# A change to a kernel

A Trainium2 kernel in raw Bass. Each change is traced through the code before it is run; then its result is given, and at the end why.

## The inputs

The reference program's inputs, by name, type and shape:

~~~text
x: float32 [32, 32, 128]
ctx_1024: float32 [32, 257, 128]
L0_xattn_wq: float32 [128, 128]
L0_xattn_bq: float32 [128]
L0_xattn_wk: float32 [128, 128]
L0_xattn_bk: float32 [128]
L0_xattn_wv: float32 [128, 128]
L0_xattn_bv: float32 [128]
L0_xattn_wo: float32 [128, 128]
L0_xattn_bo: float32 [128]
L0_attn_WA: float32 [128, 128]
L0_attn_WB: float32 [128, 128]
L0_attn_WAf: float32 [128, 128]
L0_attn_WBf: float32 [128, 128]
L0_attn_w1: float32 [1, 128]
L0_attn_w2: float32 [1, 128]
L0_attn_b: float32 [1]
L0_attn_Wc: float32 [1, 128]
L0_ffn_gate_kernel: float32 [128, 8]
L0_ffn_w0: float32 [8, 128, 512]
L0_ffn_w1: float32 [8, 128, 512]
L0_ffn_wo: float32 [8, 512, 128]
~~~

## The kernel

This version passes the check below. Parts that the changes do not touch are left out, as marked.

~~~python
from contextlib import ExitStack
import concourse.bass as bass
from concourse import mybir
F32 = mybir.dt.float32
F32R = mybir.dt.float32r
BF16 = mybir.dt.bfloat16
I32 = mybir.dt.int32
U32 = mybir.dt.uint32
ALU = mybir.AluOpType
ACT = mybir.ActivationFunctionType
AX = mybir.AxisListType
B, SQ, D = 32, 32, 128
SKV = 257
KEYS = 256
H, HD = 16, 8
G, J = 4, 4
TOK = B * SQ
NT = TOK // 128
BPT = 128 // SQ
E, F, FC = 8, 512, 4
HALF = TOK // 2
HT = NT // 2
TOPK = 2
SLOT_TILES = (TOPK * TOK + E * 127) // 128
SLOT_BUFS = 6
TABLE_ROWS = TOPK * TOK
ROW = D + 2
EPS = 1e-5
Q_SCALE = float(HD) ** -0.5
# ... lines 30 to 35 stand in the diff
            return stack.enter_context(nc.sbuf_tensor(name, shape, dt))
        def sem(name):
            return stack.enter_context(nc.semaphore(name))
        x_tok = sb("x_tok", [128, NT, D])
        x1_tok = sb("x1_tok", [128, NT, D])
        x2_tok = sb("x2_tok", [128, NT, D])
        w_sb = sb("w_sb", [128, 6 * D])
        vec_sb = sb("vec_sb", [128, 6])
        row_sb = sb("row_sb", [128, 1, D])
        gate_sb = sb("gate_sb", [128, E])
        last_sb = sb("last_sb", [128, B])
# ... lines 47 to 52 stand in the diff
        norm_tok = sb("norm_tok", [128, NT, D])
        norm_ft = sb("norm_ft", [128, TOK])
        stats = sb("stats", [128, NT, 6])
        mean_var = sb("mean_var", [128, NT, 2])
        var_eps = sb("var_eps", [128, NT])
        minus_half = sb("minus_half", [128, NT])
        rstd = sb("rstd", [128, NT])
        minus_mean = sb("minus_mean", [128, HT])
        shift = sb("shift", [128, HT])
        q_ft = sb("q_ft", [128, TOK])
        qbd_sb = [sb(f"qbd_sb{n}", [128, BPT, J, SQ]) for n in range(2)]
        k_last = sb("k_last", [128, B])
        v_last = sb("v_last", [128, B])
        ctx_sb = [sb(f"ctx_sb{n}", [128, BPT, KEYS]) for n in range(CTX_BUFS)]
# ... lines 67 to 90 left out
        before = sb("before", [128, 128], BF16)
        ones = sb("ones", [128, 128], BF16)
        expert_before = sb("expert_before", [128, E, E])
        tile_starts = sb("tile_starts", [128, E])
        tile_no = sb("tile_no", [128, SLOT_TILES])
# ... lines 96 to 104 left out
        row_back = sb("row_back", [128, 2, TOPK, NT])
        slot_nos = sb("slot_nos", [128, 128])
# ... lines 107 to 113 left out
        rows_tok = sb("rows_tok", [128, NT, TOPK, ROW])
        empty_row = sb("empty_row", [128, ROW])
# ... lines 116 to 127 left out
        bank = [stack.enter_context(nc.psum_tensor(f"bank{n}", [128, 512], F32)) for n in range(8)]
        s_bank = bank[0:4]
        pt_bank = bank[4:6]
        kv_bank = bank[6]
        o_bank = bank[7]
        x_in = [sem(f"x_in{n}") for n in range(2)]
        w_in, vec_in, row_in, gate_in, last_in = (
            sem(n) for n in ("w_in", "vec_in", "row_in", "gate_in", "last_in"))
        ctx_in = [sem(f"ctx_in{n}") for n in range(CTX_BUFS)]
        expert_in, table_stored, out_started = (sem(n) for n in ("expert_in", "table_stored", "out_started"))
        slot_in = [sem(f"slot_in{n}") for n in range(SLOT_BUFS)]
        out_done = sem("out_done")
        kv_done, k_ready, k_last_ready, v_ready, qbd_ready = (
            sem(n) for n in ("kv_done", "k_ready", "k_last_ready", "v_ready", "qbd_ready"))
        scores_done, max_ready, probs_ready, pt_done, pt0_ready, pt1_ready = (
            sem(n) for n in ("scores_done", "max_ready", "probs_ready", "pt_done", "pt0_ready", "pt1_ready"))
        last_kept, pv_done, o_masked_ready, o_half_ready, o_added = (
            sem(n) for n in ("last_kept", "pv_done", "o_masked_ready", "o_half_ready", "o_added"))
        masks_ready, scales_ready, scale_rows_ready, spread_done, spread_read, att_ready = (
            sem(n) for n in ("masks_ready", "scales_ready", "scale_rows_ready", "spread_done", "spread_read", "att_ready"))
        slot_turned, slot_ft_ready, gate_half_done, up_half_done, silu_ready, hid_ready = (
            sem(n) for n in ("slot_turned", "slot_ft_ready", "gate_half_done", "up_half_done",
                             "silu_ready", "hid_ready"))
        meta_kept = sem("meta_kept")
        gate_w_ready, up_w_ready, y_done, y_ready = (
            sem(n) for n in ("gate_w_ready", "up_w_ready", "y_done", "y_ready"))
# ... lines 154 to 165 stand in the diff
        logits_done, top_ready, top_w_ready, chosen_ready, ranks_done = (
            sem(n) for n in ("logits_done", "top_ready", "top_w_ready", "chosen_ready", "ranks_done"))
        empty_ready, twin_ready, tile_expert_ready, x2_ready = (
            sem(n) for n in ("empty_ready", "twin_ready", "tile_expert_ready", "x2_ready"))
        in_tile_ready, row_in_tile_ready, at_slot_ready, slot_row_done, slot_row_ready = (
            sem(n) for n in ("in_tile_ready", "row_in_tile_ready", "at_slot_ready", "slot_row_done", "slot_row_ready"))
        block = stack.enter_context(nc.Block())
        def tile(t):
            return slice(t * 128, (t + 1) * 128)
        def half(n):
            return slice(n * HALF, (n + 1) * HALF)
        def half_tiles(n):
            return slice(n * HT, (n + 1) * HT)
        def half_batches(n):
# ... lines 180 to 196 stand in the diff
            sp.wait_ge(empty_ready, 1)
            sp.dma_start(table[TABLE_ROWS:TABLE_ROWS + 1, :], empty_row[0:1, :]).then_inc(table_stored, 16)
            sp.dma_start(w01_sb[:, 0, :, :], w01[0]).then_inc(expert_in, 16)
            sp.dma_start(wo_sb[:, 0, :, :], wo[0]).then_inc(expert_in, 16)
            for i in range(1, B // BPT):
                if i >= CTX_BUFS:
                    sp.wait_ge(kv_done, BPT * (i - CTX_BUFS + 1))
                    sp.dma_start(ctx_sb[i % CTX_BUFS][:], ctx_keys[:, BPT * i:BPT * (i + 1), :]
                                 ).then_inc(ctx_in[i % CTX_BUFS], 16)
                sp.dma_start(w01_sb[:, i, :, :], w01[i]).then_inc(expert_in, 16)
                sp.dma_start(wo_sb[:, i, :, :], wo[i]).then_inc(expert_in, 16)
            sp.wait_ge(x2_ready, 2)
            sp.dma_start(out.rearrange("(t p) d -> p t d", p=128), x2_tok[:]).then_inc(out_started, 16)
            for c in range(TOPK):
                if c == 1:
                    sp.wait_ge(twin_ready, 2)
                sp.wait_ge(top_w_ready, c + 1)
                sp.dma_start(table[TOK * c:TOK * (c + 1), :].rearrange("(t p) r -> p t r", p=128),
                             rows_tok[:, :, c, :]).then_inc(table_stored, 16)
            sp.wait_ge(out_done, 16 * SLOT_TILES)
        @block.gpsimd
        def _(pool):
            steps = [0]
            def own(ins):
                steps[0] += 1
                ins.then_inc(pool_step, 1)
                pool.wait_ge(pool_step, steps[0])
            def inverse_roots(nth):
                pool.wait_ge(var_ready, 2 * nth - 1)
                first = slice(0, HT)
                own(pool.tensor_tensor(rstd[:, first], var_eps[:, first], minus_half[:, first], ALU.pow))
                pool.tensor_tensor(shift[:], minus_mean[:], rstd[:, first], ALU.mult).then_inc(shift_ready, 1)
                pool.wait_ge(var_ready, 2 * nth)
# ... lines 230 to 237 stand in the diff
            own(pool.memset(head_block[:], 1.0))
            own(pool.affine_select(out=head_block[:], in_=head_block[:], compare_op=ALU.is_ge, fill=0.0,
# ... lines 240 to 274 stand in the diff
                    pool.tensor_copy(turn_gate[m][:, 0:D], ident[:])
                    pool.tensor_copy(turn_gate[m][:, D:D + 1], vec_sb[:, (V_W1, V_W2)[m]])
                pool.memset(turn_gate[2][:, D:D + 1], 0.0)
                pool.tensor_scalar(turn_gate[2][:, 0:D], ident[:], -1.0, None, ALU.mult).then_inc(turn_gate_ready, 1)
                pool.wait_ge(row_in, 16)
                for n in range(2):
                    pool.wait_ge(x_in[n], 16)
                pool.tensor_tensor(x1_tok[:], x_tok[:], row_sb[:, 0, :].unsqueeze(1).to_broadcast([128, NT, D]),
                                   ALU.add).then_inc(xbo_ready, 1)
            def last_key(b):
                if b >= K_BUFS:
                    pool.wait_ge(scores_done, G * (b - K_BUFS + 1))
                pool.tensor_copy(k_sb[b % K_BUFS][:, KEYS:SKV], k_last[:, b:b + 1]).then_inc(k_last_ready, 1)
# ... lines 288 to 293 stand in the diff
                                   head_mask[:].unsqueeze(1).unsqueeze(3).to_broadcast(shape), ALU.mult
                                   ).then_inc(qbd_ready, 1)
# ... lines 296 to 298 left out
            def add_heads(b):
                pool.wait_ge(o_masked_ready, b + 1)
                m, h = o_masked[b % 2], o_half[b % 2]
                pool.tensor_tensor(h[:], m[:, 0:2, :], m[:, 2:4, :], ALU.add).then_inc(o_half_ready, 1)
                pool.wait_ge(o_half_ready, b + 1)
                pool.tensor_tensor(o_ft[:, SQ * b:SQ * (b + 1)], h[:, 0, :], h[:, 1, :], ALU.add).then_inc(o_added, 1)
            def spread_scales(i):
# ... lines 306 to 308 left out
                shape = [128, 2 * BPT * G, SQ]
                pool.tensor_tensor(scale_rows[:].rearrange("p s k g q -> p (s k g) q"),
# ... lines 311 to 349 stand in the diff
                                        bass.IndirectOffsetOnAxis(slot_row[:, s:s + 1], 0)
                                        ).then_inc(slot_in[s % SLOT_BUFS], 16)
            pool.wait_ge(in_tile_ready, 1)
            ne = [128, TOPK, NT, SLOT_TILES]
# ... lines 354 to 357 left out
            pool.wait_ge(table_stored, 16 * (TOPK + 1))
# ... lines 359 to 362 left out
            for s in range(SLOT_TILES):
# ... lines 364 to 368 left out
                pool.indirect_dma_start(
                    out, bass.IndirectOffsetOnAxis(y_tok[s % 2][:], 0), y_sb[s % 2][:], None,
                    bounds_check=last_token, oob_is_err=False, compute_op=ALU.add).then_inc(out_done, 16)
# ... lines 372 to 376 left out
        def _(act):
            def normalise(nth, src, dst):
                act.wait_ge(shift_ready, nth)
                for t in range(HT):
                    last = act.activation(dst[:, t, :], src[:, t, :], ACT.Identity, scale=rstd[:, t:t + 1],
                                          bias=shift[:, t:t + 1])
                last.then_inc(normed[0], 1)
# ... lines 384 to 397 stand in the diff
                    act.wait_ge(scores_done, G * (b - K_BUFS + 1))
                act.activation(k_sb[b % K_BUFS][:, 0:KEYS], kv_bank[:, 0:KEYS], ACT.Identity,
                               bias=vec_sb[:, V_BK]).then_inc(k_ready, 1)
            def softmax(b):
# ... lines 402 to 404 left out
                for g in range(G):
                    act.wait_ge(max_ready, G * b + g + 1)
                    act.activation(p_sb[b % 2][:, g, :], s_bank[g][:, 0:SKV], ACT.Exp, bias=neg_max[b % 2][:, g:g + 1],
                                   accum_out=sum_last[:, 0, b, g:g + 1]).then_inc(probs_ready, 1)
            def turned(b):
                act.wait_ge(pt_done, 2 * (b + 1))
                if b >= 2:
# ... lines 412 to 417 stand in the diff
                if b >= 2:
# ... lines 419 to 426 stand in the diff
                               ACT.Copy).then_inc(xf_ready, 1)
            for n in range(2):
                act.wait_ge(mix_turned, n + 1)
                for m in range(2):
                    gate_columns = bank[(6, 4)[n] + m][:, 0:2 * (D + 1)].rearrange("p (t c) -> p t c", c=D + 1)[:, :, D]
# ... lines 432 to 439 stand in the diff
                               scale=1.0 - 2.0 * c).then_inc(top_w_ready, 1)
            act.activation(table_loader[:], minus_half[:, 0:1], ACT.Silu)
            def slot_features(s):
# ... lines 443 to 445 left out
                act.activation(slot_ft[s % 2][:], bank[7][:, 0:128], ACT.Copy).then_inc(slot_ft_ready, 1)
            def gate_weights(s):
# ... lines 448 to 450 left out
                act.activation(w01_now[s % 2][:, 0, :], w01_sb[:, bass.ds(expert, 1), 0, :].rearrange("p e f -> p (e f)"),
                               ACT.Copy).then_inc(gate_w_ready, 1)
            act.wait_ge(expert_in, 32 * E)
# ... lines 454 to 466 left out
        def _(pe):
            def keep_clock_up(products, free_bank):
                for _ in range(products):
                    pe.matmul(free_bank[:], ident[:], w_sb[:, 0:512], start=True, stop=True)
            def turn(nth, n, src, dst):
                pe.wait_ge(normed[n], nth)
# ... lines 473 to 482 stand in the diff
                else:
# ... lines 484 to 490 stand in the diff
                    last = pe.matmul(kv_bank[:, KEYS + 128 * t:KEYS + 128 * (t + 1)], ctx[:, k, tile(t)],
                                     w_sb[:, W_V], start=True, stop=True)
                last.then_inc(kv_done, 1)
            def scores(b):
                pe.wait_ge(k_ready, b + 1)
# ... lines 496 to 504 stand in the diff
                              k_sb[b % K_BUFS][rows, :], start=True, stop=True).then_inc(scores_done, 1)
            def turn_probs(b):
# ... lines 507 to 513 left out
            def spread(i):
                pe.wait_ge(scale_rows_ready, i + 1)
                for g in range(G):
                    last = pe.matmul(o_bank[SQ * g:SQ * (g + 1), 128:128 + 2 * 128], head_rows[:].rearrange("p j d -> p (j d)"),
                                     scale_rows[:, :, :, g, :], start=True, stop=True)
                last.then_inc(spread_done, 1)
            def weigh_values(b):
# ... lines 521 to 528 stand in the diff
                    for t in range(2):
                        last = pe.matmul(o_bank[SQ * g:SQ * (g + 1), 0:128], v_sb[b % V_BUFS][:, t, SQ * g:SQ * (g + 1)],
                                         pt_sb[b % 2][:, t, tile(g)], start=(t == 0), stop=(t == 1))
# ... lines 532 to 546 stand in the diff
                    scores(b + 1)
# ... lines 548 to 553 stand in the diff
            def output_product(n):
                pe.wait_ge(att_ready, HT * (n + 1))
                for t in range(HT):
                    last = pe.matmul(bank[2 + n][:, tile(t)], att_ft[:, tile(HT * n + t)], w_sb[:, W_O],
                                     start=True, stop=True)
                last.then_inc(wo_done, 1)
            output_product(0)
            pe.wait_ge(o_masked_ready, B)
            spread(NT - 1)
# ... lines 563 to 571 stand in the diff
            pe.wait_ge(turn_gate_ready, 1)
            for n in range(2):
# ... lines 574 to 576 left out
                for t in range(HT):
                    b = slice(BPT * (HT * n + t), BPT * (HT * n + t + 1))
                    tokens = (xf_ft[:, b, :].rearrange("p b q -> p (b q)"), xb_ft[:, b, :].rearrange("p b q -> p (b q)"),
                              norm_ft[:, tile(HT * n + t)])
                    for m in range(3):
                        last = pe.matmul(mixed(n, t), tokens[m], turn_gate[m][:], start=(m == 0), stop=(m == 2))
                last.then_inc(mix_turned, 1)
# ... lines 584 to 592 stand in the diff
                last.then_inc(logits_done, 1)
            pe.wait_ge(chosen_ready, 1)
            pe.wait_ge(consts_ready, 10)
# ... lines 596 to 614 left out
            def turn_slots(s):
# ... lines 616 to 618 left out
                pe.transpose(bank[7][:, 0:128], slot_sb[s % SLOT_BUFS][:, 0:D], ident[:]).then_inc(slot_turned, 1)
# ... lines 620 to 639 left out
            pe.wait_ge(expert_in, 32 * E)
# ... lines 641 to 656 left out
        def _(dve):
            steps = [0]
            def own(ins):
                steps[0] += 1
                ins.then_inc(dve_step, 1)
                dve.wait_ge(dve_step, steps[0])
            def statistics(n, src):
                for t in range(HT * n, HT * (n + 1)):
                    last = dve.bn_stats(stats[:, t, :], src[:, t, :])
                own(last)
                for t in range(HT * n, HT * (n + 1)):
                    last = dve.bn_aggr(mean_var[:, t, :], stats[:, t, :])
                own(last)
                if n == 0:
                    dve.tensor_scalar(minus_mean[:], mean_var[:, 0:HT, 0], -1.0, None, ALU.mult)
                dve.tensor_scalar(var_eps[:, half_tiles(n)], mean_var[:, half_tiles(n), 1], EPS, None, ALU.add
                                  ).then_inc(var_ready, 1)
            def normalise(nth, src, dst):
                dve.wait_ge(rstd_ready, nth)
                for t in range(HT, NT):
                    last = dve.tensor_scalar(dst[:, t, :], src[:, t, :], mean_var[:, t, 0:1],
                                             rstd[:, t:t + 1], ALU.subtract, ALU.mult)
                last.then_inc(normed[1], 1)
# ... lines 680 to 701 stand in the diff
                    dve.tensor_reduce(neg_max[b % 2][:, g:g + 1], s_bank[g][:, 0:SKV], AX.X, ALU.max,
                                      negate=True).then_inc(max_ready, 1)
            def values(b):
# ... lines 705 to 707 left out
                dve.tensor_copy(v_sb[b % V_BUFS][:].rearrange("p t d -> p (t d)"), kv_bank[:, KEYS:512]).then_inc(v_ready, 1)
            def turned(b):
# ... lines 710 to 712 left out
                dve.tensor_copy(pt_sb[b % 2][:, 0, :], pt_bank[0][:]).then_inc(pt0_ready, 1)
            def take_output(b):
                dve.wait_ge(pv_done, b + 1)
                if b >= BPT and b % BPT == 0:
# ... lines 717 to 722 stand in the diff
            def scale_tile(i):
                dve.wait_ge(last_kept, BPT * (i + 1))
# ... lines 725 to 730 left out
            def finish_tile(i):
                dve.wait_ge(spread_done, i + 1)
                dve.wait_ge(kl_ready, 1)
                shape = [128, BPT, SQ]
# ... lines 735 to 737 left out
                dve.wait_ge(o_added, BPT * (i + 1))
                dve.tensor_tensor(keys_part[:], o_bank[:, 128:256], o_ft[:, tile(i)], ALU.mult).then_inc(spread_read, 1)
                dve.wait_ge(spread_read, i + 1)
                dve.scalar_tensor_tensor(out=att_ft[:, tile(i)], in0=last_part[:], scalar=vec_sb[:, V_BV],
                                         in1=keys_part[:], op0=ALU.add, op1=ALU.add).then_inc(att_ready, 1)
            values(0)
            for b in range(B + 3):
                if b >= 3:
                    take_output(b - 3)
                    if b - 3 >= BPT and (b - 3) % BPT == 0:
                        finish_tile((b - 3) // BPT - 1)
                if b < B:
# ... lines 750 to 755 stand in the diff
                    scale_tile(b // BPT - 1)
            finish_tile(NT - 1)
            dve.wait_ge(xbo_ready, 1)
            for n in range(2):
                dve.wait_ge(wo_done, n + 1)
# ... lines 761 to 768 stand in the diff
                                bank[2 + n][:].rearrange("p (b q) -> p b q", q=SQ)[:, :, 1:SQ]).then_inc(xb_ready, 1)
            for n in range(2):
                dve.wait_ge(gamma_ready, n + 1)
                dve.wait_ge(u_x1_ready, n + 1)
                for t in range(HT):
                    last = dve.scalar_tensor_tensor(out=x2_tok[:, HT * n + t, :], in0=mixed(n, t)[:, 0:D],
                                                    scalar=gamma[:, HT * n + t:HT * n + t + 1],
                                                    in1=u_x1[:, HT * n + t, :], op0=ALU.mult, op1=ALU.add)
# ... lines 777 to 784 stand in the diff
                for t in range(HT * n, HT * (n + 1)):
                    last = dve.max(top[:, t, :], logits[:, t % HT, :])
                own(last)
                dve.tensor_tensor(top_d[:, half_tiles(n)], top[:, half_tiles(n), 0], top[:, half_tiles(n), 1],
                                  ALU.subtract).then_inc(top_ready, 1)
# ... lines 790 to 792 left out
            dve.wait_ge(consts_ready, 10)
# ... lines 794 to 798 left out
            dve.tensor_tensor(chosen[:], pick[:, 0, :, :], pick[:, 1, :, :], ALU.add).then_inc(chosen_ready, 1)
# ... lines 800 to 818 left out
            dve.tensor_tensor(in_tile[:], slot_tile[:].unsqueeze(3).to_broadcast(ne),
                              tile_no[:].unsqueeze(1).unsqueeze(1).to_broadcast(ne), ALU.is_equal).then_inc(in_tile_ready, 1)
            for c in range(TOPK):
                shape = [128, NT, 128]
                dve.tensor_tensor(at_slot[:, NT * c:NT * (c + 1), :], slot_in_tile[:, c, :].unsqueeze(2).to_broadcast(shape),
                                  slot_nos[:].unsqueeze(1).to_broadcast(shape), ALU.is_equal).then_inc(at_slot_ready, 1)
# ... lines 825 to 895 left out
~~~

## The check

Each version is built for the chip and then run in the instruction-level simulator with its race detector on. The run must end, and the outputs must be finite and agree with the reference within bounds. A version can fail by a data race, a semaphore race, a deadlock, NaN or inf, wrong values, a read of memory that it has not written, or a refusal by the build. The simulator fills memory that was never written with NaN and refuses most reads of bytes that still belong to an earlier tile.

## Change 1, to the kernel above

~~~diff
--- before.py
+++ after.py
@@ -30,6 +30,8 @@
 W_Q, W_K, W_V, W_O, W_B, W_BF = (slice(n * D, (n + 1) * D) for n in range(6))
 V_BQ, V_BK, V_BV, V_W1, V_W2, V_B = (slice(n, n + 1) for n in range(6))
 K_BUFS, V_BUFS, CTX_BUFS = 3, 4, 3
+HEAD_GROUPS = ((0, 1), (1, 4), (4, 8))
+LATE_TILES = HEAD_GROUPS[2]
 def build(nc, x, ctx_keys, ctx_last, weights, vectors, rows, gate, w01, wo, out):
     with ExitStack() as stack:
         def sb(name, shape, dt=F32):
@@ -47,6 +49,7 @@
         ident = sb("ident", [128, 128])
         head_block = sb("head_block", [128, H])
         head_mask = sb("head_mask", [128, J])
+        scaled_mask = sb("scaled_mask", [128, J])
         head_rows = sb("head_rows", [128, J, HD])
         query_ident = sb("query_ident", [128, SQ])
         expert_no = sb("expert_no", [128, E])
@@ -154,12 +157,16 @@
         pool_step, dve_step = sem("pool_step"), sem("dve_step")
         consts_ready, xbo_ready, blocks_ready = (
             sem(n) for n in ("consts_ready", "xbo_ready", "blocks_ready"))
+        ctx_first_in = sem("ctx_first_in")
+        head_var, head_shift, head_rstd, head_turned, head_ft_ready, head_q_done, head_q_ready = (
+            sem(n) for n in ("head_var", "head_shift", "head_rstd", "head_turned", "head_ft_ready", "head_q_done", "head_q_ready"))
+        head_normed = [sem(f"head_normed{n}") for n in range(3)]
+        late_ft_ready, late_q_ready = sem("late_ft_ready"), sem("late_q_ready")
         var_ready, norm_turned = sem("var_ready"), sem("norm_turned")
         shift_ready, rstd_ready = sem("shift_ready"), sem("rstd_ready")
         normed = [sem(f"normed{n}") for n in range(2)]
         norm_ft_ready = [sem(f"norm_ft_ready{n}") for n in range(2)]
-        kl_done, kl_ready, q_done, q_ready, wo_done = (
-            sem(n) for n in ("kl_done", "kl_ready", "q_done", "q_ready", "wo_done"))
+        kl_done, kl_ready, wo_done = sem("kl_done"), sem("kl_ready"), sem("wo_done")
         turn_gate_ready, mix_done, xf_ready, xb_ready, edges_ready, mix_turned, gamma_ready, u_x1_ready = (
             sem(n) for n in ("turn_gate_ready", "mix_done", "xf_ready", "xb_ready", "edges_ready", "mix_turned",
                              "gamma_ready", "u_x1_ready"))
@@ -180,17 +187,20 @@
             return slice(n * B // 2, (n + 1) * B // 2)
         def mixed(n, t):
             return bank[(6, 4)[n] + t // 2][:, (D + 1) * (t % 2):(D + 1) * (t % 2 + 1)]
+        def late_step(b):
+            i = LATE_TILES[0] + (b - 1) // 2
+            if b < 1 or i >= LATE_TILES[1]:
+                return None, None
+            return ("turn", "queries")[(b - 1) % 2], i
         def slot_loads(s):
             return 16 * (s // SLOT_BUFS + 1)
         @block.sync
         def _(sp):
-            for n in range(2):
-                sp.dma_start(x_tok[:, half_tiles(n), :], x[half(n), :].rearrange("(t p) d -> p t d", p=128)
-                             ).then_inc(x_in[n], 16)
-            sp.dma_start(w_sb[:], weights).then_inc(w_in, 16)
+            sp.dma_start(x_tok[:, 0, :], x[tile(0), :]).then_inc(x_in[0], 16)
+            sp.dma_start(x_tok[:, 1:NT, :], x[128:TOK, :].rearrange("(t p) d -> p t d", p=128)).then_inc(x_in[1], 16)
             sp.dma_start(vec_sb[:], vectors).then_inc(vec_in, 16)
-            sp.dma_start(last_sb[:], ctx_last).then_inc(last_in, 16)
-            for i in range(CTX_BUFS):
+            sp.dma_start(ctx_sb[0][:, 1:BPT, :], ctx_keys[:, 1:BPT, :]).then_inc(ctx_in[0], 16)
+            for i in range(1, CTX_BUFS):
                 sp.dma_start(ctx_sb[i][:], ctx_keys[:, BPT * i:BPT * (i + 1), :]).then_inc(ctx_in[i], 16)
             sp.dma_start(row_sb[:], rows.partition_broadcast(128)).then_inc(row_in, 16)
             sp.dma_start(gate_sb[:], gate).then_inc(gate_in, 16)
@@ -230,8 +240,15 @@
                 second = slice(HT, NT)
                 pool.tensor_tensor(rstd[:, second], var_eps[:, second], minus_half[:, second], ALU.pow
                                    ).then_inc(rstd_ready, 1)
+            def head_inverse_roots(n):
+                pool.wait_ge(head_var, n + 1)
+                t = slice(*HEAD_GROUPS[n])
+                if n == 2:
+                    pool.tensor_tensor(rstd[:, t], var_eps[:, t], minus_half[:, t], ALU.pow).then_inc(head_rstd, 1)
+                else:
+                    own(pool.tensor_tensor(rstd[:, t], var_eps[:, t], minus_half[:, t], ALU.pow))
+                    pool.tensor_tensor(shift[:, t], minus_mean[:, t], rstd[:, t], ALU.mult).then_inc(head_shift, 1)
             own(pool.memset(minus_half[:], -0.5))
-            inverse_roots(1)
             own(pool.memset(ident[:], 0.0))
             pool.affine_select(out=ident[:], in_=ident[:], compare_op=ALU.not_equal, fill=1.0, base=0,
                                pattern=[[-1, 128]], channel_multiplier=1).then_inc(consts_ready, 1)
@@ -240,35 +257,37 @@
                                    base=0, pattern=[[-HD, H]], channel_multiplier=1))
             pool.affine_select(out=head_block[:], in_=head_block[:], compare_op=ALU.is_ge, fill=0.0,
                                base=HD - 1, pattern=[[HD, H]], channel_multiplier=-1).then_inc(blocks_ready, 1)
-            own(pool.memset(head_rows[:], 1.0))
-            own(pool.affine_select(out=head_rows[:], in_=head_rows[:], compare_op=ALU.is_ge, fill=0.0,
-                                   base=0, pattern=[[-SQ, J], [0, HD]], channel_multiplier=1))
-            pool.affine_select(out=head_rows[:], in_=head_rows[:], compare_op=ALU.is_ge, fill=0.0,
-                               base=SQ - 1, pattern=[[SQ, J], [0, HD]], channel_multiplier=-1).then_inc(blocks_ready, 1)
-            pool.wait_ge(last_in, 16)
-            pool.iota(expert_no[:], [[1, E]], base=0, channel_multiplier=0,
-                      allow_small_or_imprecise_dtypes=True).then_inc(consts_ready, 1)
-            own(pool.memset(empty_row[:], 0.0))
-            pool.memset(empty_row[:, D + 1:ROW], float(TOK)).then_inc(empty_ready, 1)
-            pool.iota(rows_tok[:, :, :, D + 1], [[128, NT], [0, TOPK]], base=0, channel_multiplier=1,
-                      allow_small_or_imprecise_dtypes=True).then_inc(consts_ready, 1)
-            pool.iota(tile_starts[:], [[128, E]], base=0, channel_multiplier=0,
-                      allow_small_or_imprecise_dtypes=True).then_inc(consts_ready, 1)
-            pool.iota(tile_no[:], [[1, SLOT_TILES]], base=0, channel_multiplier=0,
-                      allow_small_or_imprecise_dtypes=True).then_inc(consts_ready, 1)
-            pool.iota(row_back[:, 0, :, :], [[-TOK, TOPK], [-128, NT]], base=TABLE_ROWS - 128, channel_multiplier=0,
-                      allow_small_or_imprecise_dtypes=True)
-            pool.iota(row_back[:, 1, :, :], [[0, TOPK], [0, NT]], base=128, channel_multiplier=-1,
-                      allow_small_or_imprecise_dtypes=True).then_inc(consts_ready, 1)
-            pool.iota(slot_nos[:], [[1, 128]], base=0, channel_multiplier=0,
-                      allow_small_or_imprecise_dtypes=True).then_inc(consts_ready, 1)
-            pool.memset(ones[:], 1.0).then_inc(consts_ready, 1)
-            own(pool.memset(before[:], 1.0))
-            own(pool.memset(expert_before[:], 1.0))
-            pool.affine_select(out=before[:], in_=before[:], compare_op=ALU.is_gt, fill=0.0, base=0,
-                               pattern=[[1, 128]], channel_multiplier=-1).then_inc(consts_ready, 1)
-            pool.affine_select(out=expert_before[:], in_=expert_before[:], compare_op=ALU.is_gt, fill=0.0,
-                               base=0, pattern=[[1, E], [-1, E]], channel_multiplier=0).then_inc(consts_ready, 1)
+            head_inverse_roots(0)
+            head_inverse_roots(1)
+            def expert_constants():
+                own(pool.memset(head_rows[:], 1.0))
+                own(pool.affine_select(out=head_rows[:], in_=head_rows[:], compare_op=ALU.is_ge, fill=0.0,
+                                       base=0, pattern=[[-SQ, J], [0, HD]], channel_multiplier=1))
+                pool.affine_select(out=head_rows[:], in_=head_rows[:], compare_op=ALU.is_ge, fill=0.0,
+                                   base=SQ - 1, pattern=[[SQ, J], [0, HD]], channel_multiplier=-1).then_inc(blocks_ready, 1)
+                pool.iota(expert_no[:], [[1, E]], base=0, channel_multiplier=0,
+                          allow_small_or_imprecise_dtypes=True).then_inc(consts_ready, 1)
+                own(pool.memset(empty_row[:], 0.0))
+                pool.memset(empty_row[:, D + 1:ROW], float(TOK)).then_inc(empty_ready, 1)
+                pool.iota(rows_tok[:, :, :, D + 1], [[128, NT], [0, TOPK]], base=0, channel_multiplier=1,
+                          allow_small_or_imprecise_dtypes=True).then_inc(consts_ready, 1)
+                pool.iota(tile_starts[:], [[128, E]], base=0, channel_multiplier=0,
+                          allow_small_or_imprecise_dtypes=True).then_inc(consts_ready, 1)
+                pool.iota(tile_no[:], [[1, SLOT_TILES]], base=0, channel_multiplier=0,
+                          allow_small_or_imprecise_dtypes=True).then_inc(consts_ready, 1)
+                pool.iota(row_back[:, 0, :, :], [[-TOK, TOPK], [-128, NT]], base=TABLE_ROWS - 128, channel_multiplier=0,
+                          allow_small_or_imprecise_dtypes=True)
+                pool.iota(row_back[:, 1, :, :], [[0, TOPK], [0, NT]], base=128, channel_multiplier=-1,
+                          allow_small_or_imprecise_dtypes=True).then_inc(consts_ready, 1)
+                pool.iota(slot_nos[:], [[1, 128]], base=0, channel_multiplier=0,
+                          allow_small_or_imprecise_dtypes=True).then_inc(consts_ready, 1)
+                pool.memset(ones[:], 1.0).then_inc(consts_ready, 1)
+                own(pool.memset(before[:], 1.0))
+                own(pool.memset(expert_before[:], 1.0))
+                pool.affine_select(out=before[:], in_=before[:], compare_op=ALU.is_gt, fill=0.0, base=0,
+                                   pattern=[[1, 128]], channel_multiplier=-1).then_inc(consts_ready, 1)
+                pool.affine_select(out=expert_before[:], in_=expert_before[:], compare_op=ALU.is_gt, fill=0.0,
+                                   base=0, pattern=[[1, E], [-1, E]], channel_multiplier=0).then_inc(consts_ready, 1)
             def side_constants():
                 pool.wait_ge(vec_in, 16)
                 for m in range(2):
@@ -288,6 +307,10 @@
             def queries(i):
                 if i >= 2:
                     pool.wait_ge(scores_done, G * BPT * (i - 1))
+                if i < LATE_TILES[0]:
+                    pool.wait_ge(head_q_ready, 1)
+                else:
+                    pool.wait_ge(late_q_ready, i - LATE_TILES[0] + 1)
                 shape = [128, BPT, J, SQ]
                 pool.tensor_tensor(qbd_sb[i % 2][:],
                                    q_ft[:, tile(i)].rearrange("p (k q) -> p k q", q=SQ).unsqueeze(2).to_broadcast(shape),
@@ -311,39 +334,38 @@
                                    scales[:].rearrange("p s n -> p (s n)").unsqueeze(2).to_broadcast(shape),
                                    query_ident[:].unsqueeze(1).to_broadcast(shape), ALU.mult).then_inc(scale_rows_ready, 1)
             pool.wait_ge(kl_ready, 1)
-            pool.wait_ge(masks_ready, 2)
             last_key(0)
             last_key(1)
-            pool.wait_ge(q_ready, 1)
-            queries(0)
-            pool.wait_ge(q_ready, 2)
+            head_inverse_roots(2)
+            expert_constants()
+            pool.wait_ge(masks_ready, 2)
             for b in range(B + 3):
                 if b + 2 < B:
                     last_key(b + 2)
-                if b % BPT == 0 and b + BPT < B:
-                    queries(b // BPT + 1)
                 if 1 <= b <= B:
                     keep_last(b - 1)
+                if b % BPT == 1 and b + BPT < B:
+                    queries(b // BPT + 1)
                 if b >= 3:
                     add_heads(b - 3)
                 if b % BPT == 1 and b > BPT:
                     spread_scales(b // BPT - 1)
-                if b == 2:
+                if b == 4:
                     side_constants()
-            inverse_roots(2)
+            inverse_roots(1)
             u = norm_ft[:].rearrange("p (b q) -> p b q", q=SQ)
             for n in range(2):
                 b = half_batches(n)
-                pool.wait_ge(norm_ft_ready[n], 2)
+                pool.wait_ge(norm_ft_ready[n], 1)
                 pool.tensor_copy(xf_ft[:, b, 0:1], u[:, b, 0:1])
                 pool.tensor_copy(xb_ft[:, b, SQ - 1:SQ], u[:, b, SQ - 1:SQ]).then_inc(edges_ready, 1)
             for n in range(2):
                 t = half_tiles(n)
                 pool.tensor_tensor(u_x1[:, t, :], norm_tok[:, t, :], x1_tok[:, t, :], ALU.add).then_inc(u_x1_ready, 1)
-            inverse_roots(3)
+            inverse_roots(2)
             for n in range(2):
                 t = half_tiles(n)
-                pool.wait_ge(normed[n], 3)
+                pool.wait_ge(normed[n], 2)
                 pool.tensor_copy(rows_tok[:, t, 1, 0:D], rows_tok[:, t, 0, 0:D]).then_inc(twin_ready, 1)
             def gather(s):
                 pool.indirect_dma_start(slot_sb[s % SLOT_BUFS][:], None, table,
@@ -384,14 +406,27 @@
             def features(nth, src_bank):
                 act.wait_ge(norm_turned, 2 * nth - 1)
                 act.activation(norm_ft[:, half(0)], src_bank[:], ACT.Copy).then_inc(norm_ft_ready[0], 1)
+            act.dma_start(w_sb[:], weights).then_inc(w_in, 16)
+            act.dma_start(last_sb[:], ctx_last).then_inc(last_in, 16)
+            act.dma_start(ctx_sb[0][:, 0, :], ctx_keys[:, 0, :]).then_inc(ctx_first_in, 16)
             act.wait_ge(pool_step, 1)
             act.activation(table_loader[:], minus_half[:, 0:1], ACT.Exp)
+            def head_normalise(n):
+                act.wait_ge(head_shift, n + 1)
+                for t in range(*HEAD_GROUPS[n]):
+                    last = act.activation(norm_tok[:, t, :], x_tok[:, t, :], ACT.Identity, scale=rstd[:, t:t + 1],
+                                          bias=shift[:, t:t + 1])
+                last.then_inc(head_normed[n], 1)
+            def head_features(n, src):
+                act.wait_ge(head_turned, n + 1)
+                t = slice(128 * HEAD_GROUPS[n][0], 128 * HEAD_GROUPS[n][1])
+                act.activation(norm_ft[:, t], src, ACT.Copy).then_inc(head_ft_ready, 1)
+            head_normalise(0)
+            head_features(0, pt_bank[0][:, 0:128])
             act.wait_ge(vec_in, 16)
             act.wait_ge(kl_done, 1)
             act.activation(k_last[:], kv_bank[:, 0:B], ACT.Identity, bias=vec_sb[:, V_BK])
             act.activation(v_last[:], kv_bank[:, B:2 * B], ACT.Copy).then_inc(kl_ready, 1)
-            normalise(1, x_tok, norm_tok)
-            features(1, bank[4])
             def keys(b):
                 act.wait_ge(kv_done, b + 1)
                 if b >= K_BUFS:
@@ -412,6 +447,7 @@
                     act.wait_ge(pv_done, b - 1)
                 act.activation(pt_sb[b % 2][:, 1, :], pt_bank[1][:], ACT.Copy).then_inc(pt1_ready, 1)
             keys(0)
+            head_normalise(1)
             for b in range(B + 2):
                 if b + 1 < B:
                     keys(b + 1)
@@ -419,8 +455,10 @@
                     turned(b - 2)
                 if b < B:
                     softmax(b)
-            normalise(2, x1_tok, norm_tok)
-            features(2, bank[4])
+                if b == 0:
+                    head_features(1, o_bank[:, 0:384])
+            normalise(1, x1_tok, norm_tok)
+            features(1, bank[4])
             for n in range(2):
                 act.wait_ge(mix_done, 2 * n + 1)
                 act.activation(xf_ft[:, half_batches(n), 1:SQ], bank[n][:].rearrange("p (b q) -> p b q", q=SQ)[:, :, 1:SQ],
@@ -432,8 +470,8 @@
                     last = act.activation(gamma[:, HT * n + 2 * m:HT * n + 2 * m + 2], gate_columns, ACT.Sigmoid,
                                           bias=vec_sb[:, V_B])
                 last.then_inc(gamma_ready, 1)
-            normalise(3, x2_tok, rows_tok[:, :, 0, 0:D])
-            features(3, bank[0])
+            normalise(2, x2_tok, rows_tok[:, :, 0, 0:D])
+            features(2, bank[0])
             act.wait_ge(top_ready, 2)
             for c in range(TOPK):
                 act.activation(rows_tok[:, :, c, D], top_d[:], ACT.Sigmoid,
@@ -473,10 +511,16 @@
                 for t in range(HT):
                     last = pe.transpose(dst[:, tile(t)], src[:, HT * n + t, :], ident[:])
                 last.then_inc(norm_turned, 1)
-            pe.wait_ge(last_in, 16)
-            pe.wait_ge(w_in, 16)
-            pe.matmul(kv_bank[:, 0:B], w_sb[:, W_K], last_sb[:], start=True, stop=True)
-            pe.matmul(kv_bank[:, B:2 * B], w_sb[:, W_V], last_sb[:], start=True, stop=True).then_inc(kl_done, 1)
+            def head_turn(n, dst):
+                pe.wait_ge(head_normed[n], 1)
+                first = HEAD_GROUPS[n][0]
+                for t in range(*HEAD_GROUPS[n]):
+                    last = pe.transpose(dst[:, tile(t - first)], norm_tok[:, t, :], ident[:])
+                last.then_inc(head_turned, 1)
+            def head_queries(n, dst):
+                pe.wait_ge(head_ft_ready, n + 1)
+                t = slice(128 * HEAD_GROUPS[n][0], 128 * HEAD_GROUPS[n][1])
+                pe.matmul(dst, w_sb[:, W_Q], norm_ft[:, t], start=True, stop=True).then_inc(head_q_done, 1)
             def keys_values(b):
                 if b == 0:
                     pe.wait_ge(kl_ready, 1)
@@ -484,7 +528,10 @@
                     pe.wait_ge(k_ready, b)
                     pe.wait_ge(v_ready, b)
                 i, k = b // BPT, b % BPT
-                pe.wait_ge(ctx_in[i % CTX_BUFS], 16 * (i // CTX_BUFS + 1))
+                if b == 0:
+                    pe.wait_ge(ctx_first_in, 16)
+                else:
+                    pe.wait_ge(ctx_in[i % CTX_BUFS], 16 * (i // CTX_BUFS + 1))
                 ctx = ctx_sb[i % CTX_BUFS]
                 pe.matmul(kv_bank[:, 0:KEYS], w_sb[:, W_K], ctx[:, k, :], start=True, stop=True)
                 for t in range(2):
@@ -496,9 +543,7 @@
                 pe.wait_ge(k_last_ready, b + 1)
                 pe.wait_ge(qbd_ready, b // BPT + 1)
                 for g in range(G):
-                    if b == 0:
-                        pe.wait_ge(q_ready, 2)
-                    else:
+                    if b >= 1:
                         pe.wait_ge(probs_ready, G * (b - 1) + g + 1)
                     rows = slice(SQ * g, SQ * (g + 1))
                     pe.matmul(s_bank[g][:, 0:SKV], qbd_sb[b // BPT % 2][rows, b % BPT, :, :].rearrange("p j q -> p (j q)"),
@@ -521,8 +566,17 @@
                 pe.wait_ge(v_ready, b + 1)
                 pe.wait_ge(pt0_ready, b + 1)
                 pe.wait_ge(pt1_ready, b + 1)
-                if b >= 1:
+                if b == 0:
+                    pe.wait_ge(head_q_ready, 1)
+                else:
                     pe.wait_ge(o_masked_ready, b)
+                step, i = late_step(b)
+                if step == "turn":
+                    pe.wait_ge(head_normed[2], 1)
+                    pe.transpose(o_bank[:, 384:512], norm_tok[:, i, :], ident[:])
+                elif step == "queries":
+                    pe.wait_ge(late_ft_ready, i - LATE_TILES[0] + 1)
+                    pe.matmul(o_bank[:, 384:512], w_sb[:, W_Q], norm_ft[:, tile(i)], start=True, stop=True)
                 if b > BPT and b % BPT == 1:
                     pe.wait_ge(spread_read, b // BPT)
                 for g in range(G):
@@ -532,15 +586,17 @@
                 last.then_inc(pv_done, 1)
                 if b >= BPT and b % BPT == 0:
                     spread(b // BPT - 1)
+            pe.wait_ge(consts_ready, 1)
+            head_turn(0, pt_bank[0])
+            pe.wait_ge(w_in, 16)
+            pe.wait_ge(last_in, 16)
+            pe.matmul(kv_bank[:, 0:B], w_sb[:, W_K], last_sb[:], start=True, stop=True)
+            pe.matmul(kv_bank[:, B:2 * B], w_sb[:, W_V], last_sb[:], start=True, stop=True).then_inc(kl_done, 1)
+            head_queries(0, pt_bank[1][:, 0:128])
             keys_values(0)
-            pe.wait_ge(consts_ready, 1)
-            for n in range(2):
-                turn(1, n, norm_tok, bank[4 + n])
-            for n in range(2):
-                pe.wait_ge(norm_ft_ready[n], 1)
-                pe.matmul(bank[n][:], w_sb[:, W_Q], norm_ft[:, half(n)], start=True, stop=True).then_inc(q_done, 1)
+            scores(0)
             keys_values(1)
-            scores(0)
+            head_turn(1, o_bank)
             keys_values(2)
             for b in range(B):
                 if b + 1 < B:
@@ -548,6 +604,8 @@
                 turn_probs(b)
                 if b >= 1:
                     weigh_values(b - 1)
+                else:
+                    head_queries(1, o_bank[:, 0:384])
                 if b + 3 < B:
                     keys_values(b + 3)
             weigh_values(B - 1)
@@ -563,9 +621,9 @@
             output_product(1)
             keep_clock_up(3, bank[6])
             for n in range(2):
-                turn(2, n, norm_tok, bank[4 + n])
-            for n in range(2):
-                pe.wait_ge(norm_ft_ready[n], 2)
+                turn(1, n, norm_tok, bank[4 + n])
+            for n in range(2):
+                pe.wait_ge(norm_ft_ready[n], 1)
                 for m in range(2):
                     pe.matmul(bank[2 * m + n][:], w_sb[:, (W_B, W_BF)[m]], norm_ft[:, half(n)],
                               start=True, stop=True).then_inc(mix_done, 1)
@@ -584,9 +642,9 @@
             pe.wait_ge(gate_in, 16)
             keep_clock_up(5, bank[3])
             for n in range(2):
-                turn(3, n, rows_tok[:, :, 0, 0:D], bank[n])
-            for n in range(2):
-                pe.wait_ge(norm_ft_ready[n], 3)
+                turn(2, n, rows_tok[:, :, 0, 0:D], bank[n])
+            for n in range(2):
+                pe.wait_ge(norm_ft_ready[n], 2)
                 for t in range(HT):
                     last = pe.matmul(bank[2 + n][:, E * t:E * (t + 1)], norm_ft[:, tile(HT * n + t)], gate_sb[:],
                                      start=True, stop=True)
@@ -680,22 +738,52 @@
             def features(nth, src_bank):
                 dve.wait_ge(norm_turned, 2 * nth)
                 dve.tensor_copy(norm_ft[:, half(1)], src_bank[:]).then_inc(norm_ft_ready[1], 1)
-            for n in range(2):
-                dve.wait_ge(x_in[n], 16)
-                statistics(n, x_tok)
-            normalise(1, x_tok, norm_tok)
+            def head_statistics(n):
+                dve.wait_ge(x_in[min(n, 1)], 16)
+                group = range(*HEAD_GROUPS[n])
+                for t in group:
+                    last = dve.bn_stats(stats[:, t, :], x_tok[:, t, :])
+                own(last)
+                for t in group:
+                    last = dve.bn_aggr(mean_var[:, t, :], stats[:, t, :])
+                own(last)
+                t = slice(*HEAD_GROUPS[n])
+                if n < 2:
+                    dve.tensor_scalar(minus_mean[:, t], mean_var[:, t, 0], -1.0, None, ALU.mult)
+                dve.tensor_scalar(var_eps[:, t], mean_var[:, t, 1], EPS, None, ALU.add).then_inc(head_var, 1)
+            def head_normalise(n):
+                dve.wait_ge(head_rstd, 1)
+                for t in range(*HEAD_GROUPS[n]):
+                    last = dve.tensor_scalar(norm_tok[:, t, :], x_tok[:, t, :], mean_var[:, t, 0:1],
+                                             rstd[:, t:t + 1], ALU.subtract, ALU.mult)
+                last.then_inc(head_normed[n], 1)
+            def first_queries():
+                dve.wait_ge(vec_in, 16)
+                dve.wait_ge(masks_ready, 3)
+                dve.wait_ge(head_q_done, 1)
+                shape = [128, BPT, J, SQ]
+                dve.scalar_tensor_tensor(
+                    out=qbd_sb[0][:],
+                    in0=pt_bank[1][:, 0:128].rearrange("p (k q) -> p k q", q=SQ).unsqueeze(2).to_broadcast(shape),
+                    scalar=vec_sb[:, V_BQ],
+                    in1=scaled_mask[:].unsqueeze(1).unsqueeze(3).to_broadcast(shape),
+                    op0=ALU.add, op1=ALU.mult).then_inc(qbd_ready, 1)
+            def head_query_rows():
+                dve.wait_ge(head_q_done, 2)
+                dve.tensor_scalar(q_ft[:, 128:512], o_bank[:, 0:384], vec_sb[:, V_BQ], Q_SCALE, ALU.add, ALU.mult
+                                  ).then_inc(head_q_ready, 1)
+            head_statistics(0)
+            head_statistics(1)
             dve.wait_ge(blocks_ready, 1)
             dve.tensor_reduce(head_mask[:], head_block[:].rearrange("p (g j) -> p j g", j=J), AX.X, ALU.add
                               ).then_inc(masks_ready, 1)
             dve.wait_ge(consts_ready, 1)
             dve.tensor_reduce(query_ident[:], ident[:].rearrange("p (j q) -> p q j", q=SQ), AX.X, ALU.add
                               ).then_inc(masks_ready, 1)
-            features(1, bank[5])
-            dve.wait_ge(vec_in, 16)
-            for n in range(2):
-                dve.wait_ge(q_done, n + 1)
-                dve.tensor_scalar(q_ft[:, half(n)], bank[n][:], vec_sb[:, V_BQ], Q_SCALE, ALU.add, ALU.mult
-                                  ).then_inc(q_ready, 1)
+            dve.wait_ge(masks_ready, 2)
+            dve.tensor_scalar(scaled_mask[:], head_mask[:], Q_SCALE, None, ALU.mult).then_inc(masks_ready, 1)
+            head_statistics(2)
+            first_queries()
             def maxima(b):
                 for g in range(G):
                     dve.wait_ge(scores_done, G * b + g + 1)
@@ -717,6 +805,12 @@
                     dve.wait_ge(spread_done, b // BPT)
                 if b >= 2:
                     dve.wait_ge(o_added, b - 1)
+                step, i = late_step(b)
+                if step == "turn":
+                    dve.tensor_copy(norm_ft[:, tile(i)], o_bank[:, 384:512]).then_inc(late_ft_ready, 1)
+                elif step == "queries":
+                    dve.tensor_scalar(q_ft[:, tile(i)], o_bank[:, 384:512], vec_sb[:, V_BQ], Q_SCALE, ALU.add, ALU.mult
+                                      ).then_inc(late_q_ready, 1)
                 shape = [128, J, SQ]
                 dve.tensor_tensor(o_masked[b % 2][:], o_bank[:, 0:128].rearrange("p (j q) -> p j q", q=SQ),
                                   head_mask[:].unsqueeze(2).to_broadcast(shape), ALU.mult).then_inc(o_masked_ready, 1)
@@ -750,6 +844,10 @@
                     maxima(b)
                 if b + 1 < B:
                     values(b + 1)
+                if b == 0:
+                    head_normalise(2)
+                elif b == 1:
+                    head_query_rows()
                 if 1 <= b <= B:
                     turned(b - 1)
                 if b >= BPT and b % BPT == 0:
@@ -761,8 +859,8 @@
                 part = x1_tok[:, half_tiles(n), :].rearrange("p t d -> p (t d)")
                 own(dve.tensor_tensor(part, bank[2 + n][:], part, ALU.add))
                 statistics(n, x1_tok)
-            normalise(2, x1_tok, norm_tok)
-            features(2, bank[5])
+            normalise(1, x1_tok, norm_tok)
+            features(1, bank[5])
             for n in range(2):
                 dve.wait_ge(mix_done, 2 * n + 2)
                 dve.tensor_copy(xb_ft[:, half_batches(n), 0:SQ - 1],
@@ -777,8 +875,8 @@
                 last.then_inc(x2_ready, 1)
                 dve.wait_ge(x2_ready, n + 1)
                 statistics(n, x2_tok)
-            normalise(3, x2_tok, rows_tok[:, :, 0, 0:D])
-            features(3, bank[1])
+            normalise(2, x2_tok, rows_tok[:, :, 0, 0:D])
+            features(2, bank[1])
             for n in range(2):
                 dve.wait_ge(logits_done, n + 1)
                 logits = bank[2 + n][:, 0:HT * E].rearrange("p (t e) -> p t e", e=E)
~~~

### Trace

1. Hunks in order.
 - Constants: `HEAD_GROUPS` = (0,1), (1,4), (4,8); `LATE_TILES` = (4,8). New `scaled_mask` [128,4].
 - Semaphores: `head_*`, `late_*` and `ctx_first_in` added; `q_done`, `q_ready` removed.
 - `late_step(b)`: b=1 turn 4, b=2 queries 4, b=3 turn 5, b=4 queries 5, b=5 turn 6, b=6 queries 6, b=7 turn 7, b=8 queries 7; otherwise None.
 - SP: x split as tile 0 / tiles 1 to 7; `ctx_sb[0]` batch 0, `w_sb`, `last_sb` go to the ACT queue.
 - Pool: head roots per group, constants moved later, `queries` moved to b%4==1, side constants to b==4, later stages renumbered.
 - ACT: head normalise and features for groups 0 and 1; renumbering.
 - PE: head turns and queries through banks 4, 5, 7; late steps in `o_bank[:, 384:512]`.
 - DVE: head statistics, `first_queries` into `qbd_sb[0]`, late copies in `take_output`; renumbering.

2. DMA split. `ctx_first_in` gets 16 from one DMA and PE waits for it at b=0. b=1 waits `ctx_in[0]` >= 16, filled by the `1:BPT` load. The reload for i=3 waits `kv_done` >= 4, after both parts were read, and raises `ctx_in[0]` to 32, the value b=12 wants. `x_in[0]` covers tile 0 and `x_in[1]` tiles 1 to 7; `dve.wait_ge(x_in[min(n, 1)], 16)` matches. Closed.

3. Startup. Pool makes `minus_half`, `ident` and `head_block`, then waits `head_var` 1 and 2. DVE raises these before its `blocks_ready` wait. ACT waits `head_shift` 1; `rstd` was waited through `own` before the `shift` product. `shift[:, 1:4]` fits its 4 columns. PE waits `consts_ready` 1, the `ident` increment, and `head_normed[0]`, then turns into bank 4. ACT copies and raises `head_ft_ready`; PE writes `pt_bank[1][:, 0:128]`. No cycle.

4. Can `turn_probs(0)` overwrite banks 4 and 5 early? Bank 4: `head_queries(0)` waited `head_ft_ready` 1. Bank 5: `scores(0)` waited `qbd_ready` 1, raised by the DVE instruction that reads it. Closed.

5. `qbd_ready` now has two incrementers. Could Pool's `queries(1)` satisfy the wait for 1? It waits `head_q_ready` 1, which needs `head_q_done` 2, issued by PE after `scores(0)` passed `qbd_ready` 1. Ordered. `masks_ready` has only DVE as incrementer; `scaled_mask` waits 2 and its reader waits 3.

6. Legality of `first_queries`: one PSUM tensor input, SBUF scalar and mask, fp32 out. The free pattern has three dimensions, with steps (32, 0, 1) on `in0`. The Trainium skill calls the tensor-tensor layout "three 3-D patterns" but does not say how many dimensions the scalar-tensor-tensor form takes. A build refusal stays possible but unproved.

7. PE and DVE around b=0. `scores(0)` needs k 1, last key 1, qbd 1; `keys_values(1)` needs `v_ready` 1 from `values(0)`, after `first_queries`. `head_turn(1, o_bank)` needs `head_normed[1]`, which ACT gives after `keys(0)`. `keys_values(2)` needs `keys(1)` and `values(1)`, both reachable since `scores(0)` is done. ACT runs `softmax(0)`, then `head_features(1)`. PE's `head_queries(1)` follows `turn_probs(0)`. DVE at b=1 waits `head_q_done` 2 before `turned(0)`; PE issued that at b=0. `weigh_values(0)` waits `head_q_ready` 1, so the `o_bank` columns 0:384 are read before reuse. No deadlock.

8. Group 2: DVE `head_normalise(2)` at b=0 waits `head_rstd` 1; Pool reaches it after `last_key(1)`, with `head_var` 3 raised before `first_queries`. Closed.

9. Pool middle. `queries(2)` at b=5 waits `scores_done` 16; PE needs it for `scores(8)` at its b=7. Pool's earlier waits involve batches up to 4 and `last_key(7)` wants 20. `queries(4)` at b=13 waits `late_q_ready` 1, raised in `take_output(2)`. The last, `queries(7)` at b=25, wants 4, raised in `take_output(8)`. Closed. Constants: ten `consts_ready` increments remain.

10. Late steps in bank 7, first trip. `weigh_values(1)` waits `o_masked_ready` 1, transposes tile 4 into columns 384:512, then does its products. `take_output(1)` waits `pv_done` 2, copies, then writes `o_masked`. b=2 waits `late_ft_ready` 1 before the query product. Data in those columns is ordered, and `spread` uses only 128:384.

11. Does every PE write to bank 7 still wait for DVE readers of the whole bank? `spread(0)` is issued at the end of `weigh_values(4)`. DVE at b=7 runs `take_output(4)`, raising `o_masked_ready` to 5, and then `finish_tile(0)`, which reads `o_bank[:, 128:256]` and raises `spread_read` to 1.
 PE in `weigh_values(5)` runs `pe.wait_ge(o_masked_ready, b)` with 5, then `late_step(5)` = ("turn", 6): `pe.wait_ge(head_normed[2], 1)`, met since DVE b=0, and `pe.transpose(o_bank[:, 384:512], norm_tok[:, i, :], ident[:])`. Only after that comes `pe.wait_ge(spread_read, b // BPT)`.
 So the wait that kept PE out of bank 7 during `finish_tile(0)` now stands behind a write to that bank.

12. Is it ordered otherwise? The remaining waits of `weigh_values(5)` are `v_ready` 6, `pt0_ready` 6, `pt1_ready` 6. `values(5)` is in DVE b=4 and `turned(5)` in DVE b=6, both before `finish_tile(0)` at b=7. `turn_probs(6)` and `scores(7)` rest on the maxima of batch 6, also DVE b=6. `keys_values(8)` is PE b=5 work. None implies that `finish_tile(0)` has read. The columns differ (384:512 against 128:256), but all 128 partitions share the bank. The Trainium skill's PSUM page says TensorE writing and VectorE reading one bank and quadrant at once collide even on disjoint columns, and that guarding must be by bank × quadrant, not by address. Both are released by the same `take_output(4)`, so the overlap is likely as well as unordered.

13. Other trips: b=9, 13 and on have no late step, so the products wait for `spread_read` first. b=5 is the only exposed one. At the tail, the final turns use passes 1 and 2, with `norm_turned` 1 to 4 and `norm_ft_ready` 1 and 2 matching everywhere; `var_ready` 2·nth−1 and 2·nth match two statistics passes.

14. Weighing: no cycle and no value error found. The definite fault is the unordered bank 7 access at `weigh_values(5)` against `finish_tile(0)`. The operand form in step 6 would come earlier if refused, but nothing shown establishes that. A PSUM bank conflict is expected.

Verdict before the run: it fails with a data race (chance of passing: 12 in 100).

### Result

The version was refused by the build.

~~~text
AssertionError: scalar_tensor_tensor: in0 lowers to [[512, 128], [32, 4], [0, 4], [1, 32]], which has 3 free dimensions of more than one element; the compiler back end takes at most two besides the partition dimension (contiguous dimensions merge: slice or rearrange the operand so that they do, or issue one scalar_tensor_tensor per outer index) (the compiler back end: "ScalarTensorTensor instruction requires 2D or 3D inputs")
  line 991, in kernel: build(nc, *args, out)
  line 714, in build: @block.vector
  line 786, in _: first_queries()
  line 765, in first_queries: dve.scalar_tensor_tensor(
~~~

## Trying a fix

Step 6 left this open. Its three free dimensions on `in0` are the message's `[32, 4], [0, 4], [1, 32]`, one over the stated two; `scaled_mask` has the same form. A repair needs one instruction per batch `k`, with `qbd_ready` raised once, by the last. Step 11's late `spread_read` wait must also precede the transpose.

~~~diff
--- before.py
+++ after.py
@@ -571,4 +571,6 @@
                 else:
                     pe.wait_ge(o_masked_ready, b)
+                if b > BPT and b % BPT == 1:
+                    pe.wait_ge(spread_read, b // BPT)
                 step, i = late_step(b)
                 if step == "turn":
@@ -578,6 +580,4 @@
                     pe.wait_ge(late_ft_ready, i - LATE_TILES[0] + 1)
                     pe.matmul(o_bank[:, 384:512], w_sb[:, W_Q], norm_ft[:, tile(i)], start=True, stop=True)
-                if b > BPT and b % BPT == 1:
-                    pe.wait_ge(spread_read, b // BPT)
                 for g in range(G):
                     for t in range(2):
@@ -762,11 +762,13 @@
                 dve.wait_ge(masks_ready, 3)
                 dve.wait_ge(head_q_done, 1)
-                shape = [128, BPT, J, SQ]
-                dve.scalar_tensor_tensor(
-                    out=qbd_sb[0][:],
-                    in0=pt_bank[1][:, 0:128].rearrange("p (k q) -> p k q", q=SQ).unsqueeze(2).to_broadcast(shape),
-                    scalar=vec_sb[:, V_BQ],
-                    in1=scaled_mask[:].unsqueeze(1).unsqueeze(3).to_broadcast(shape),
-                    op0=ALU.add, op1=ALU.mult).then_inc(qbd_ready, 1)
+                shape = [128, J, SQ]
+                for k in range(BPT):
+                    last = dve.scalar_tensor_tensor(
+                        out=qbd_sb[0][:, k, :, :],
+                        in0=pt_bank[1][:, SQ * k:SQ * (k + 1)].unsqueeze(1).to_broadcast(shape),
+                        scalar=vec_sb[:, V_BQ],
+                        in1=scaled_mask[:].unsqueeze(2).to_broadcast(shape),
+                        op0=ALU.add, op1=ALU.mult)
+                last.then_inc(qbd_ready, 1)
             def head_query_rows():
                 dve.wait_ge(head_q_done, 2)
~~~

Per batch, `in0` becomes `[0, 4], [1, 32]`, the mask `[1, 4], [0, 32]`, and the output is contiguous. One increment after four instructions keeps the `qbd_ready` counts. The earlier `spread_read` wait keeps PE out of bank 7 during `finish_tile(0)`, and DVE raises it without needing `weigh_values(5)`, so no cycle arises. A further fault may lie behind the refusal, in left-out waits or another operand form, but the printed waits show none. Chance of passing: 83 in 100.

The patched version passed the check.

The run confirms that one instruction per batch is accepted and that the whole patched version ends with right values; it was not run on a chip. The split cures the refusal, with `qbd_ready` still raised once. Moving the `spread_read` wait gives up any overlap of the tile 6 transpose with `finish_tile(0)`. No run tested that hunk alone, so it is not shown that the check would have failed without it.

## Why change 1 failed

The rule that decides the case comes from the message: `scalar_tensor_tensor` takes at most two free dimensions of more than one element, after contiguous ones merge. A step-0 broadcast between two real dimensions merges with neither. Before the change the first blocks came from Pool's `queries(0)`, a `tensor_tensor`, and no printed `scalar_tensor_tensor` had to broadcast over both batches and heads.

On a chip. The build refuses this version, so no program exists and nothing reaches a chip.

The trace in hindsight. Step 6 derived the steps "(32, 0, 1)" correctly and recalled "three 3-D patterns", then left the refusal "possible but unproved". The message's "2D or 3D inputs" counts the partition dimension, so three unmerged free dimensions are one too many. The skill page's line names another layout, and Pool's `queries` gives a `tensor_tensor` the same `in0` pattern and is accepted, so neither settles this instruction; its limit comes from the message. Step 6 also left the `in1` pattern uncounted. Step 14 then ranked a simulator fault above a refusal that would come first.

The bank 7 fault of steps 11 and 12 was never reached by a run. The code does show the late transpose of `weigh_values(5)` placed before `pe.wait_ge(spread_read, b // BPT)`, with no other order against `finish_tile(0)` in the printed lines. The patched version does not have it: the wait stands before `late_step(b)`.

To carry over. When a change adds a `scalar_tensor_tensor`, with broadcast operands or without, write out each operand's pattern, merge what is contiguous, and count the free dimensions left: the build takes at most two besides the partition dimension.
